# A change to a kernel

A Trainium2 kernel in raw Bass. Each change is traced through the code before it is run; then its result is given, and at the end why.

## The inputs

The reference program's inputs, by name, type and shape:

~~~text
x: float32 [4, 512, 256]
ctx_1024: float32 [4, 512, 256]
L0_ffn_kernel: bfloat16 [256, 256]
L0_ffn_input_scale: float32 [1]
L0_ffn_kernel_scale: float32 [1]
L0_ffn_bias: bfloat16 [256]
L1_xattn_Wq: float32 [256, 256]
L1_xattn_Wkv: float32 [512, 256]
L1_xattn_Wproj: float32 [256, 256]
L1_xattn_bproj: float32 [256]
L1_ffn_router_weight: float32 [8, 256]
L1_ffn_router_bias: float32 [8]
L1_ffn_gate_up_proj: float32 [8, 1024, 256]
L1_ffn_gate_up_proj_bias: float32 [8, 1024]
L1_ffn_down_proj: float32 [8, 256, 512]
L1_ffn_down_proj_bias: float32 [8, 256]
~~~

## The kernel

This version passes the check below. Parts that the changes do not touch are left out, as marked.

~~~python
from contextlib import ExitStack
import concourse.bass as bass
import numpy as np
from concourse import mybir
F32, F16, BF16, I32 = mybir.dt.float32, mybir.dt.float16, mybir.dt.bfloat16, mybir.dt.int32
ALU, ACT, AX = mybir.AluOpType, mybir.ActivationFunctionType, mybir.AxisListType
P = 128
B, S, D = 4, 512, 256
H, HD = 16, 16
T = S // P
KD = D // P
NT = B * T
E, I = 8, 512
IT = I // P
PAIRS = H // 2
HP = PAIRS // 2
HH = H // 2
QUADS = H // 4
RING = 3
ROW = 64
KR = 3 * HD
MR = KR + 2
WS = 16.0
LIMIT, EPS = 7.0, 1e-5
QSCALE = float(HD) ** -0.5
TOPK = 4
def need(eng, sem, value):
    if not (isinstance(value, int) and value <= 0):
        eng.wait_ge(sem, value)
def tables():
# ... lines 31 to 38 left out
    for name, s, decay in (("q", scale, gamma[None, :] ** within[:, None]),
                           ("k", 1.0 / scale, gamma[None, :] ** -within[:, None])):
        cos = np.repeat(np.cos(angle) * s, 2, axis=-1)
        sin = np.repeat(np.sin(angle) * s, 2, axis=-1) * np.tile(sign, HD // 2)
# ... lines 43 to 56 left out
    out["before"] = np.tile((np.arange(E)[None, :] < np.arange(E)[:, None]).astype(np.float32)[None], (P, 1, 1))
    return out
def xattn_ffn_moe_kernel(nc, t, out):
    dram = lambda name, shape, dt: nc.dram_tensor(name, shape, dt, kind="Internal").ap()
# ... lines 61 to 65 left out
    with ExitStack() as both:
        raw = both.enter_context(nc.sbuf_tensor("raw", [P, KD * 2 * I + IT * D], F32))
        raw_b = both.enter_context(nc.sbuf_tensor("raw_b", [P, 2, 8], F32))
        w_in = both.enter_context(nc.semaphore("w_in"))
# ... lines 70 to 72 left out
def load_expert(sp, t, raw, raw_b, w_in, e):
    gu = t["gate_up_t"].rearrange("e (k p) j -> e p k j", k=KD)[e]
    sp.dma_start(raw[:, 0:KD * 2 * I].rearrange("p (k j) -> p k j", k=KD), gu).then_inc(w_in, 16)
    dn = t["down_t"].rearrange("e (k p) d -> e p k d", k=IT)[e]
    sp.dma_start(raw[:, KD * 2 * I:].rearrange("p (k d) -> p k d", k=IT), dn).then_inc(w_in, 16)
    sp.dma_start(raw_b[:, 0, :], t["gate_up_bias_t"][e]).then_inc(w_in, 16)
def phase_a(nc, t, stack0_d, stack1_d, max_d, x_d, xt_d, load_w, raw):
    with ExitStack() as ctx:
        def sb(name, shape, dt=F32):
            return ctx.enter_context(nc.sbuf_tensor(name, shape, dt))
        def sem(name):
            return ctx.enter_context(nc.semaphore(name))
# ... lines 85 to 98 left out
        x_p, x_n = sb("x_p", [P, T, D]), sb("x_n", [P, T, D])
        bn6, mv, ve, rstd = sb("bn6", [P, T, 6]), sb("mv", [P, T, 2]), sb("ve", [P, T]), sb("rstd", [P, T])
        neg_mean, shift = sb("neg_mean", [P, T]), sb("shift", [P, T])
# ... lines 102 to 110 left out
        x_b, x_q, xq_t = sb("x_b", [P, T, D], BF16), sb("x_q", [P, T, D], BF16), sb("xq_t", [P, KD, S], BF16)
# ... lines 112 to 127 left out
        misc = ctx.enter_context(nc.psum_tensor("misc", [P, 2, 512], F32))
        sc = ctx.enter_context(nc.psum_tensor("sc", [P, 2, 512], F32))
        st = ctx.enter_context(nc.psum_tensor("st", [P, 2, 512], F32))
        pv = ctx.enter_context(nc.psum_tensor("pv", [P, 2, 512], F32))
# ... lines 132 to 143 left out
        ln_bn, ln_mv, ln_ve, ln_rs, ln_out = (sem(f"ln_{n}") for n in ("bn", "mv", "ve", "rs", "out"))
# ... lines 145 to 154 left out
        r_out, r_add = sem("r_out"), sem("r_add")
        quant = sem("quant")
        xq_tr, xq_cp = sem("xq_tr"), sem("xq_cp")
        ffn_mm, ffn_y, ffn_b, ffn_x = (sem(f"ffn_{n}") for n in ("mm", "y", "b", "x"))
# ... lines 159 to 176 left out
        pr_mm, pr_x = sem("pr_mm"), sem("pr_x")
        la_bn, la_mv, la_ve, la_rs, la_out = (sem(f"la_{n}") for n in ("bn", "mv", "ve", "rs", "out"))
        tr4, t4_hi, t4_lo = sem("tr4"), sem("t4_hi"), sem("t4_lo")
        x_out = sem("x_out")
        flat = lambda ap: ap.rearrange("p t d -> p (t d)")
        LAST = B - 1
        SLOTS = 2 * H
        def prep_plan(b):
# ... lines 185 to 191 left out
            for j in range(3):
                yield t["stats"][j], ("stats", b, j)
                yield t["stats"][j] + 2.4, ("root", b, j)
                yield t["stats"][j] + 3.8, ("normalise", b, j)
            yield t["rotate"], ("rotate", b, 0)
            for i, (half, w) in enumerate(TURN0):
                yield t["turn0"][i], ("turn0", b, (half, w))
                yield t["turn0"][i] + 1.1, ("turn0_high", b, (half, w))
                yield t["turn0"][i] + 1.8, ("turn0_low", b, (half, w))
            for half in range(2):
                yield t["stack0"][half], ("stack0", b, half)
# ... lines 203 to 232 left out
        def maxima_plan(b, half):
            first, last, rows = MAXIMA[half]
            n = 2 * HH
            for i in range(n):
                yield first + i * (last - first) / n, ("maxima", b, (half, i // T, i % T))
            yield rows, ("max_split", b, half)
            yield rows + 0.5, ("max_turn", b, half)
            yield rows + 1.2, ("max_copy", b, half)
        def attention_plan(b):
            for slot in range(SLOTS):
                time = ATT + SLOT * slot
                yield time, ("score", b, slot)
                yield time + 0.3, ("exp", b, slot)
                if slot % 2:
                    yield time + VALUES, ("values", b, slot // 2)
            for q in range(QUADS):
                for name, after in QUAD:
                    yield ATT + SLOT * 8 * (q + 1) + after, (name, b, q)
# ... lines 251 to 265 left out
        def all_steps():
            plans = [(QUANTISE_WEIGHTS, ("quantise_weights", 0, 0))]
            for b in range(B):
                for plan in (prep_plan(b), maxima_plan(b, 0), maxima_plan(b, 1), attention_plan(b), out_plan(b)):
                    plans += [(time + PERIOD * b, step) for time, step in plan]
            return [step for _, step in sorted(plans, key=lambda s: s[0])]
        BANKS = {"turn0": ("misc", 1), "state": ("misc", 1), "r_outs": ("misc", 1), "turn_q": ("misc", 2),
                 "linear": ("misc", 2), "turn3": ("misc", 1), "qk": ("misc", 1), "v": ("misc", 1),
                 "den": ("misc", 1), "den_turn": ("misc", 1), "o_proj": ("misc", 1), "turn4": ("misc", 1),
                 "r_scores": ("sc", 2), "maxima": ("sc", 2), "max_turn": ("sc", 1)}
        READ_IN = {"turn0": ("turn0_high", "turn0_low"), "state": ("state_sum",), "r_outs": ("r_add",),
# ... lines 277 to 281 left out
        def bank(name, arg, i=0):
            pair, n = bank_no[name, arg]
            return (misc if pair == "misc" else sc)[:, (n + i) % 2, :]
        def banks_free(planned):
            order, done = [], set()
            filled = {"misc": [None, None], "sc": [None, None]}
            def emit(step):
                if step in done:
                    return
                name, b, arg = step
                if name in BANKS:
# ... lines 293 to 300 left out
            for step in planned:
                emit(step)
            return order
        def run(steps):
            used = {"misc": 0, "sc": 0}
            for name, b, arg in banks_free(all_steps()):
                if name in BANKS:
                    pair, n = BANKS[name]
                    bank_no[name, arg] = (pair, used[pair])
                    used[pair] += n
                if name in steps:
                    steps[name](b, arg)
        block = ctx.enter_context(nc.Block())
        @block.sync
        def _(sp):
            n_const = [0]
            def const(dst, src):
                sp.dma_start(dst, src).then_inc(const_in, 16)
                n_const[0] += 1
            def load_x(b):
                sp.dma_start(x_p[:], t["x"].rearrange("(b t p) d -> b p t d", b=B, t=T)[b]).then_inc(x_in, 16)
            def load_ctx(b):
                for dst, name in ((ctx_n, "ctx"), (ctx_s, "ctx_swapped")):
                    sp.dma_start(dst[:], t[name].rearrange("(b t p) d -> b p t d", b=B, t=T)[b]).then_inc(ctx_in, 16)
            def load_ctx_t(b):
                sp.dma_start(ctx_t[:], t["ctx_t"].rearrange("(k p) (b n) -> b p k n", k=KD, b=B)[b]).then_inc(ctx_t_in, 16)
# ... lines 327 to 345 left out
            def to_stack():
                return [(w, par, j, (0, 0, 1)[j] if w == 0 else (0, 1, 0)[j])
                        for w in range(2) for par in range(2) for j in range(3)]
            def part(stack, w, hl, half, par):
                return stack[w, hl].rearrange("(f q r d) n -> f r d q n", f=2, q=HP, r=2)[half, par]
            def turn0_low(b, arg):
                half, w = arg
                if (half, w) == TURN0[0]:
                    need(sp, st0_in, b * 2 * 12 * 16)
                sp.wait_ge(t0_lo, b * 4 + TURN0.index(arg) + 1)
                for hl in range(2):
                    sp.dma_start(stack0_d[w, hl].rearrange("(f p) n -> f p n", f=2)[half],
                                 t0[w][hl][:, half, :]).then_inc(st0_out[half], 16)
            def stack0(b, half):
                sp.wait_ge(st0_out[half], (b + 1) * 4 * 16)
                need(sp, r_sc, b * 16 + half * 8)
                for w, par, j, hl in to_stack():
                    row = par * ROW + j * HD
                    dst = (sq0 if w == 0 else kz0)[row:row + HD]
                    sp.dma_start(dst, part(stack0_d, w, hl, half, par)).then_inc(st0_in, 16)
            def qk_low(b, n):
                if n == 0:
                    for half in range(2):
                        need(sp, st1_in[half], b * 12 * 16)
                w, half = 1 - n // 2, n % 2
                sp.wait_ge(qk_lo, b * 4 + n + 1)
                for hl in range(2):
                    sp.dma_start(stack1_d[w, hl].rearrange("(f p) n -> f p n", f=2)[half],
                                 t1[hl][:, half, :]).then_inc(st1_out[half], 16)
            def stack1(b, half):
                sp.wait_ge(st1_out[half], (b + 1) * 4 * 16)
                need(sp, s_mm, b * 64 - 32 + half * 32)
                for w, par, j, hl in to_stack():
                    row = par * ROW + j * HD
                    dst = (sq1 if w == 0 else kz1)[row:row + HD, half]
                    sp.dma_start(dst, part(stack1_d, w, hl, half, par)).then_inc(st1_in[half], 16)
            def max_copy(b, half):
                sp.wait_ge(m_cp, b * 2 + half + 1)
                need(sp, m_in[half], b * 32)
                sp.dma_start(max_d[half], max_t[:]).then_inc(m_out, 16)
                sp.wait_ge(m_out, (b * 2 + half + 1) * 16)
                need(sp, s_mm, b * 64 - 32 + half * 32)
                for par in range(2):
                    sp.dma_start(sq1[par * ROW + KR:par * ROW + MR, half],
                                 max_d[half].rearrange("(r l q) n -> r l q n", r=2, l=2)[par]).then_inc(m_in[half], 16)
            def next_ctx(b, _):
                sp.wait_ge(v0_lo, b + 1)
                sp.wait_ge(rot_k, (b + 1) * 2)
                sp.wait_ge(upd, (b + 1) * 2)
                if b < LAST:
                    load_ctx(b + 1)
            def next_ctx_t(b, _):
                if b < LAST:
                    sp.wait_ge(v_mm, (b + 1) * 2)
                    sp.wait_ge(qk_mm, b * 4 + 2)
                    load_ctx_t(b + 1)
            def next_x(b, _):
                sp.wait_ge(ffn_x, (b + 1) * 2)
                sp.dma_start(x_d.rearrange("(b t) p d -> b p t d", b=B)[b], x_p[:]).then_inc(x_mid, 16)
                if b < LAST:
                    sp.wait_ge(ln_out, (b + 1) * 3)
                    sp.wait_ge(x_mid, (b + 1) * 16)
                    load_x(b + 1)
                else:
                    sp.wait_ge(rot_q, B * 2)
                    sp.wait_ge(rot_k, B * 2)
                    load_w(sp, 0)
            def x_back_(b, _):
                sp.wait_ge(x_mid, (b + 1) * 16)
                if b == 0:
                    sp.wait_ge(w8_step, W8_STEPS)
                need(sp, x_out, b * 3 * 16)
                sp.dma_start(x_a[:], x_d.rearrange("(b t) p d -> b p t d", b=B)[b]).then_inc(x_back, 16)
            def out_store(b, _):
                sp.wait_ge(pr_x, (b + 1) * 2)
                sp.dma_start(x_d.rearrange("(b t) p d -> b p t d", b=B)[b], x_a[:]).then_inc(x_out, 16)
                sp.wait_ge(t4_lo, (b + 1) * 2)
                for hl in range(2):
                    sp.dma_start(xt_d[hl][b], x4[hl][:]).then_inc(x_out, 16)
            run({"turn0_low": turn0_low, "stack0": stack0, "qk_low": qk_low, "stack1": stack1, "max_copy": max_copy,
                 "next_ctx": next_ctx, "next_ctx_t": next_ctx_t, "next_x": next_x, "x_back": x_back_, "out_store": out_store})
            sp.wait_ge(x_out, B * 3 * 16)
        @block.gpsimd
        def _(pool):
            pool.memset(half_power[:], -0.5).then_inc(half_ok, 1)
            pool.wait_ge(half_ok, 1)
            def root(ve_t, nm_t, rs_t, sh_t, s_ve, s_rs, n):
                pool.wait_ge(s_ve, 2 * n)
                pool.tensor_tensor(rs_t[:], ve_t[:], half_power[:], ALU.pow).then_inc(s_rs, 1)
                pool.wait_ge(s_rs, 2 * n - 1)
                pool.tensor_tensor(sh_t[:], nm_t[:], rs_t[:], ALU.mult).then_inc(s_rs, 1)
            def root_(b, j):
                root(ve, neg_mean, rstd, shift, ln_ve, ln_rs, b * 3 + j + 1)
            def rotate_k(b, _):
                if isinstance(b, int) and b == 0:
# ... lines 441 to 444 left out
                for i in range(T):
                    pool.tensor_tensor(k_r[:, i], ctx_n[:, i], k_cos[:, i], ALU.mult)
                    ins = pool.tensor_tensor(ctx_s[:, i], ctx_s[:, i], k_sin[:, i], ALU.mult)
                ins.then_inc(rot_k, 1)
                pool.wait_ge(rot_k, b * 2 + 1)
                for i in range(T):
                    ins = pool.tensor_tensor(k_r[:, i], k_r[:, i], ctx_s[:, i], ALU.add)
                ins.then_inc(rot_k, 1)
            def split_ctx_low(b, _):
                pool.wait_ge(v0_hi, b + 1)
                for i in range(T):
                    ins = pool.tensor_tensor(v0[:, i, 1], ctx_n[:, i], v0[:, i, 0], ALU.subtract)
                ins.then_inc(v0_lo, 1)
            def r_low(b, arg):
                half, c = arg
                for g in range(2):
                    n = half * 8 + c * 2 + g
                    pool.wait_ge(r_hi, b * 16 + n + 1)
                    pool.tensor_tensor(rs[1][:, c % 2, 4 * g:4 * g + 4, :], rm[:, n % 2],
                                       rs[0][:, c % 2, 4 * g:4 * g + 4, :], ALU.subtract).then_inc(r_lo, 1)
            def den_spread_(b, q):
                n = b * QUADS + q
                pool.wait_ge(den_rec, n + 1)
                need(pool, den_turn, n)
                pool.tensor_copy(rden_rows[:].rearrange("p (a r) -> p a r", r=32),
                                 rden[:, :, None].to_broadcast([P, T * 4, 32])).then_inc(den_spread, 1)
            def root_a(b, _):
                root(ve_a, neg_mean_a, rstd_a, shift_a, la_ve, la_rs, b + 1)
            run({"root": root_, "rotate_k": rotate_k, "split_ctx_low": split_ctx_low, "r_low": r_low, "den_spread": den_spread_, "root_a": root_a})
        @block.scalar
        def _(act):
            def centre(x, dst, rs_, sh_, s_rs, s_out, n):
                act.wait_ge(s_rs, 2 * n)
                for i in range(T):
                    ins = act.activation(dst[:, i, :], x[:, i, :], ACT.Identity, bias=sh_[:, i:i + 1], scale=rs_[:, i:i + 1])
                ins.then_inc(s_out, 1)
            def normalise(b, j):
                if j == 0:
                    need(act, tr3, b * 2)
                if j == 1:
                    need(act, quant, b * QUANT_STEPS)
                if j == 2:
                    act.wait_ge(rot_q, (b + 1) * 2)
                centre(x_p, x_b if j == 1 else x_n, rstd, shift, ln_rs, ln_out, b * 3 + j + 1)
            def normalise_a(b, _):
                need(act, tr4, b * 2)
                centre(x_a, x_an, rstd_a, shift_a, la_rs, la_out, b + 1)
            def split_ctx(b, _):
                act.wait_ge(ctx_in, (b + 1) * 32)
                need(act, r_out, b * 8)
                act.activation(v0[:, :, 0], ctx_n[:], ACT.Copy).then_inc(v0_hi, 1)
            def turn0_high(b, arg):
                half, w = arg
                if (half, w) == TURN0[0]:
                    need(act, st0_out[0], b * 4 * 16)
                    need(act, st0_out[1], b * 4 * 16)
                    need(act, r_out, b * 8)
                act.wait_ge(tr0, b * 4 + TURN0.index(arg) + 1)
                act.activation(t0[w][0][:, half, :], bank("turn0", arg), ACT.Copy).then_inc(t0_hi, 1)
            def state_low(b, half):
                act.wait_ge(state_ok, (b * 2 + half + 1) * 5)
                need(act, r_out, b * 8 - 4 + half * 4)
                act.activation(state_s[0][:, half], state[:], ACT.Copy).then_inc(state_hi, 1)
            def r_high(b, arg):
                half, c = arg
                for g in range(2):
                    n = half * 8 + c * 2 + g
                    act.wait_ge(r_mask, b * 16 + n + 1)
                    need(act, r_out, b * 8 + half * 4 + c - 1)
                    act.activation(rs[0][:, c % 2, 4 * g:4 * g + 4, :], rm[:, n % 2], ACT.Copy).then_inc(r_hi, 1)
            def linear_scale(b, _):
                for u in range(2):
                    n = b * 2 + u + 1
                    act.wait_ge(ffn_mm, n)
                    need(act, ffn_b, n - 1)
                    act.activation(y_a[:].rearrange("p t d -> p (t d)"), bank("linear", 0, u), ACT.Copy,
                                   scale=s_both[:, 0:1]).then_inc(ffn_y, 1)
            def turn3_take(b, k):
                act.wait_ge(tr3, b * 2 + k + 1)
                need(act, qk_mm, b * 4)
                act.activation(x3[:, k, :], bank("turn3", k), ACT.Copy).then_inc(t3_ok, 1)
            def qk_high(b, n):
                act.wait_ge(qk_mm, b * 4 + n + 1)
                need(act, st1_out[n % 2], (b * 4 + 2 * (n // 2)) * 16)
                act.activation(t1[0][:, n % 2, :], bank("qk", n), ACT.Copy).then_inc(qk_hi, 1)
            def v_take(b, u):
                act.wait_ge(v_mm, b * 2 + u + 1)
                need(act, pv_mm, (b - 1) * SLOTS // 2)
                act.activation(v1[b % 2][:, 2 * u:2 * u + 2, :, 0:HD],
                               bank("v", u).rearrange("p (t h d) -> p t h d", t=2, h=H),
                               ACT.Copy).then_inc(v_ok, 1)
            def exp(b, slot):
                n = b * SLOTS + slot
                for i in range(2):
                    act.wait_ge(s_mm, 2 * n + i + 1)
                    if i == 0:
                        need(act, pv_mm, n // 2 - RING + 1)
                    act.activation(p32[:, n // 2 % RING, 2 * (n % 2) + i, :], st[:, i, :], ACT.Exp, scale=QSCALE).then_inc(s_exp, 1)
            def o_take_(b, q):
                act.wait_ge(pv_mm, b * SLOTS // 2 + 4 * (q + 1))
                need(act, o_norm, b * QUADS + q - 1)
                act.activation(o_raw[:, q % 2, :], pv[:, q % 2, :], ACT.Copy).then_inc(o_take, 1)
            def turn4_high(b, k):
                act.wait_ge(tr4, b * 2 + k + 1)
                need(act, x_out, b * 3 * 16)
                act.activation(x4[0][:, k, :], bank("turn4", k), ACT.Copy).then_inc(t4_hi, 1)
            run({"normalise": normalise, "normalise_a": normalise_a, "split_ctx": split_ctx, "turn0_high": turn0_high, "state_low": state_low, "r_high": r_high,
                 "linear_scale": linear_scale, "turn3_take": turn3_take, "qk_high": qk_high, "v_take": v_take, "exp": exp, "o_take": o_take_, "turn4_high": turn4_high})
        @block.vector
        def _(dve):
            def steps(sem_):
                count = [0]
                def done(ins):
                    count[0] += 1
                    ins.then_inc(sem_, 1)
                    dve.wait_ge(sem_, count[0])
                return done, count
            def to_e4m3(v, m, dst, done):
                done(dve.tensor_scalar(m.bitcast(I32), v.bitcast(I32), 0x7F800000, None, ALU.bitwise_and))
                done(dve.tensor_scalar(m, m, 2.0 ** -6, 1.5 * 2.0 ** 20, ALU.max, ALU.mult))
                done(dve.tensor_tensor(v, v, m, ALU.add))
                done(dve.tensor_tensor(v, v, m, ALU.subtract))
                done(dve.tensor_scalar(m, v, 1.1 * 2.0 ** 119, 0.0, ALU.mult, ALU.mult))
                return dve.tensor_tensor(dst, v, m, ALU.add)
            dve.memset(kz1[:], 1.0).then_inc(ones_ok, 1)
            for i in range(2):
                dve.memset(v1[i][:, :, :, HD:2 * HD], 1.0).then_inc(const_ok, 1)
            def quantise_weights(b, _):
                dve.wait_ge(masks_in, 3 * 16)
                dve.tensor_copy(ident16[:], ident[:]).then_inc(const_ok, 1)
                dve.tensor_copy(ident_bf[:], ident[:]).then_inc(const_ok, 1)
                dve.wait_ge(const_in, N_CONST * 16)
                done, count = steps(w8_step)
                dve.reciprocal(r_in[:], s_in[:])
                dve.tensor_tensor(s_both[:], s_in[:], s_k[:], ALU.mult)
                done(dve.reciprocal(r_k[:], s_k[:]))
                done(dve.tensor_scalar(w8a, w8_raw[:].rearrange("p k d -> p (k d)"), r_k[:, 0:1], None, ALU.mult))
                done(to_e4m3(w8a, w8b, w8[:].rearrange("p k d -> p (k d)"), done))
                assert count[0] == W8_STEPS
            def variance(x, bn6_, mv_, ve_, nm_, s_bn, s_mv, s_ve, n):
                for i in range(T):
                    ins = dve.bn_stats(bn6_[:, i, :], x[:, i, :])
                ins.then_inc(s_bn, 1)
                dve.wait_ge(s_bn, n)
                for i in range(T):
                    ins = dve.bn_aggr(mv_[:, i, :], bn6_[:, i, :])
                ins.then_inc(s_mv, 1)
                dve.wait_ge(s_mv, n)
                dve.tensor_scalar(ve_[:], mv_[:, :, 1], EPS, None, ALU.add).then_inc(s_ve, 1)
                dve.tensor_scalar(nm_[:], mv_[:, :, 0], -1.0, None, ALU.mult).then_inc(s_ve, 1)
            def stats(b, j):
                n = b * 3 + j
                need(dve, ln_out, n)
                if j == 0:
                    dve.wait_ge(x_in, (b + 1) * 16)
                if j == 1:
                    dve.wait_ge(r_add, (b + 1) * 8)
                if j == 2:
                    dve.wait_ge(ffn_x, (b + 1) * 2)
                variance(x_p, bn6, mv, ve, neg_mean, ln_bn, ln_mv, ln_ve, n + 1)
            def rotate(b, _):
                if isinstance(b, int) and b == 0:
                    dve.wait_ge(q_table_in, 2 * 16)
                dve.wait_ge(ln_out, b * 3 + 1)
                need(dve, tr0, b * 4)
                need(dve, quant, b * QUANT_STEPS)
                two = lambda a: a[:].rearrange("p t (i two) -> p (t i) two", two=2)
                dve.tensor_tensor(q_r[:], x_n[:], q_cos[:], ALU.mult)
                for i in range(2):
                    ins = dve.tensor_tensor(two(q_s)[:, :, i], two(x_n)[:, :, 1 - i], two(q_sin)[:, :, i], ALU.mult)
                ins.then_inc(rot_q, 1)
                dve.wait_ge(rot_q, b * 2 + 1)
                dve.tensor_tensor(q_r[:], q_r[:], q_s[:], ALU.add).then_inc(rot_q, 1)
            def turn0_low(b, arg):
                half, w = arg
                dve.wait_ge(t0_hi, b * 4 + TURN0.index(arg) + 1)
                dve.tensor_tensor(t0[w][1][:, half, :], bank("turn0", arg), t0[w][0][:, half, :],
                                  ALU.subtract).then_inc(t0_lo, 1)
            def state_sum(b, half):
                n = (b * 2 + half) * 5
                dve.wait_ge(upd, b * 2 + half + 1)
                need(dve, state_hi, b * 2 + half)
                need(dve, state_lo, b * 2 + half)
                u = bank("state", half).rearrange("p (c n) -> p c n", c=T)
                dve.tensor_tensor(state[:, 0], u[:, 0], chunk_decay[:, half], ALU.mult).then_inc(state_ok, 1)
                for c in range(1, T - 1):
                    dve.wait_ge(state_ok, n + 2 * c - 1)
                    dve.tensor_tensor(state[:, c], u[:, c], state[:, c - 1], ALU.add).then_inc(state_ok, 1)
                    dve.wait_ge(state_ok, n + 2 * c)
                    dve.tensor_tensor(state[:, c], state[:, c], chunk_decay[:, half], ALU.mult).then_inc(state_ok, 1)
            def state_low(b, half):
                dve.wait_ge(state_hi, b * 2 + half + 1)
                dve.tensor_tensor(state_s[1][:, half], state[:], state_s[0][:, half], ALU.subtract).then_inc(state_lo, 1)
            def r_mask_(b, arg):
                half, c = arg
                for g in range(2):
                    n = half * 8 + c * 2 + g
                    dve.wait_ge(r_sc, b * 16 + n + 1)
                    need(dve, r_hi, b * 16 + n - 1)
                    need(dve, r_lo, b * 16 + n - 1)
                    dve.tensor_tensor(rm[:, n % 2], bank("r_scores", arg, g).rearrange("p (h n) -> p h n", h=4),
                                      causal[:, None, :].to_broadcast([P, 4, P]), ALU.mult).then_inc(r_mask, 1)
            def r_add_(b, arg):
                half, c = arg
                dve.wait_ge(r_out, b * 8 + half * 4 + c + 1)
                xs = x_p[:, c, half * P:(half + 1) * P]
                dve.tensor_tensor(xs, bank("r_outs", arg)[:, 0:P], xs, ALU.add).then_inc(r_add, 1)
            def quantise(b, i):
                count = [(0, 3, 5)[i]]
                def done(ins):
                    count[0] += 1
                    ins.then_inc(quant, 1)
                    dve.wait_ge(quant, b * QUANT_STEPS + count[0])
                v, m = flat(qa[:]), flat(qb[:])
                if i == 0:
                    dve.wait_ge(ln_out, b * 3 + 2)
                    dve.wait_ge(tr0, (b + 1) * 4)
                    done(dve.tensor_scalar(v, flat(x_b[:]), r_in[:, 0:1], None, ALU.mult))
                    done(dve.tensor_scalar(m.bitcast(I32), v.bitcast(I32), 0x7F800000, None, ALU.bitwise_and))
                    done(dve.tensor_scalar(m, m, 2.0 ** -6, 1.5 * 2.0 ** 20, ALU.max, ALU.mult))
                if i == 1:
                    done(dve.tensor_tensor(v, v, m, ALU.add))
                    done(dve.tensor_tensor(v, v, m, ALU.subtract))
                if i == 2:
                    done(dve.tensor_scalar(m, v, 1.1 * 2.0 ** 119, 0.0, ALU.mult, ALU.mult))
                    need(dve, xq_tr, b * 2)
                    done(dve.tensor_tensor(flat(x_q[:]), v, m, ALU.add))
                    assert count[0] == QUANT_STEPS
            def copy_q(b, _):
                for k in range(KD):
                    dve.wait_ge(xq_tr, b * 2 + k + 1)
                    need(dve, ffn_mm, b * 2)
                    dve.tensor_copy(xq_t[:, k, :], bank("turn_q", 0, k)[:, 0:256].bitcast(BF16)).then_inc(xq_cp, 1)
            def linear_add(b, _):
                for u in range(2):
                    n = b * 2 + u + 1
                    dve.wait_ge(ffn_y, n)
                    need(dve, ffn_x, n - 1)
                    dve.tensor_tensor(y_b[:], y_a[:], bias0[:, None, :].to_broadcast([P, 2, D]),
                                      ALU.add).then_inc(ffn_b, 1)
                    dve.wait_ge(ffn_b, n)
                    xs = x_p[:, 2 * u:2 * u + 2, :]
                    dve.tensor_tensor(xs, xs, y_b[:], ALU.add).then_inc(ffn_x, 1)
            def qk_low(b, n):
                dve.wait_ge(qk_hi, b * 4 + n + 1)
                dve.tensor_tensor(t1[1][:, n % 2, :], bank("qk", n), t1[0][:, n % 2, :],
                                  ALU.subtract).then_inc(qk_lo, 1)
            def maxima(b, arg):
                half, pair, qt = arg
                if pair == 0 and qt == 0:
                    need(dve, m_16, b * 4 + half * 2)
                n = b * 32 + half * 16 + pair * T + qt + 1
                dve.wait_ge(m_sc, n)
                dve.tensor_reduce(neg_max[:, qt, :, pair], sc[:], AX.X, ALU.max, negate=True).then_inc(m_max, 1)
            def max_split(b, half):
                dve.wait_ge(m_max, b * 32 + half * 16 + 16)
                need(dve, m_tr, b * 2 + half)
                dve.tensor_copy(max16[:, :, :, 0, :], neg_max[:]).then_inc(m_16, 1)
                dve.wait_ge(m_16, b * 4 + half * 2 + 1)
                dve.tensor_tensor(max16[:, :, :, 1, :], neg_max[:], max16[:, :, :, 0, :],
                                  ALU.subtract).then_inc(m_16, 1)
            def max_copy(b, half):
                dve.wait_ge(m_tr, b * 2 + half + 1)
                need(dve, m_out, (b * 2 + half) * 16)
                dve.tensor_copy(max_t[:], bank("max_turn", half)[0:4 * HP, 0:256].bitcast(F16)).then_inc(m_cp, 1)
            def den_rec_(b, q):
                n = b * QUADS + q
                dve.wait_ge(den_mm, n + 1)
                need(dve, den_spread, n)
                dve.reciprocal(rden[:], bank("den", q)[:, 0:T * 4]).then_inc(den_rec, 1)
            def o_norm_(b, q):
                dve.wait_ge(den_turn, b * QUADS + q + 1)
                need(dve, pr_mm, b * 2)
                dve.tensor_tensor(o_t[:, q, :], bank("den_turn", q), o_raw[:, q % 2, :], ALU.mult).then_inc(o_norm, 1)
            def x_bias_(b, _):
                dve.wait_ge(x_back, (b + 1) * 16)
                dve.tensor_tensor(x_a[:], x_a[:], biasp[:, None, :].to_broadcast([P, T, D]), ALU.add).then_inc(x_bias, 1)
            def o_add(b, u):
                dve.wait_ge(x_bias, b + 1)
                dve.wait_ge(pr_mm, b * 2 + u + 1)
                xs = x_a[:, 2 * u:2 * u + 2, :].rearrange("p t d -> p (t d)")
                dve.tensor_tensor(xs, bank("o_proj", u), xs, ALU.add).then_inc(pr_x, 1)
            def stats_a(b, _):
                need(dve, la_out, b)
                dve.wait_ge(pr_x, (b + 1) * 2)
                variance(x_a, bn6_a, mv_a, ve_a, neg_mean_a, la_bn, la_mv, la_ve, b + 1)
            def turn4_low(b, k):
                dve.wait_ge(t4_hi, b * 2 + k + 1)
                dve.tensor_tensor(x4[1][:, k, :], bank("turn4", k), x4[0][:, k, :], ALU.subtract).then_inc(t4_lo, 1)
            run({"quantise_weights": quantise_weights,
                 "stats": stats, "rotate": rotate, "turn0_low": turn0_low,
                 "state_sum": state_sum, "state_low": state_low, "r_mask": r_mask_, "r_add": r_add_,
                 "quantise": quantise, "copy_q": copy_q, "linear_add": linear_add,
                 "qk_low": qk_low, "maxima": maxima, "max_split": max_split, "max_copy": max_copy,
                 "den_rec": den_rec_, "o_norm": o_norm_, "x_bias": x_bias_, "o_add": o_add,
                 "stats_a": stats_a, "turn4_low": turn4_low})
        @block.tensor
        def _(pe):
            pe.wait_ge(masks_in, 3 * 16)
            def quantise_weights(b, _):
                pe.wait_ge(const_ok, CONSTS)
                pe.wait_ge(w8_step, W8_STEPS)
            THREE = ((0, 0), (0, 1), (1, 0))
            read = {"misc": [None, None], "sc": [None, None]}
            def take(name, arg, read_by, i=0):
                last = read[bank_no[name, arg][0]]
                if last[0] is not None:
                    pe.wait_ge(*last[0])
                last[:] = [last[1], read_by]
                return bank(name, arg, i)
            def turn(to, src, col):
                for i in range(T):
                    ins = pe.transpose(to[:, i * P:(i + 1) * P], src[:, i, col * P:(col + 1) * P], ident[:])
                return ins
            def turn0(b, arg):
                half, w = arg
                to = take("turn0", arg, (t0_lo, b * 4 + TURN0.index(arg) + 1))
                pe.wait_ge(rot_q if w == 0 else rot_k, (b + 1) * 2)
                turn(to, q_r if w == 0 else k_r, half).then_inc(tr0, 1)
            def state_(b, half):
                to = take("state", half, (state_ok, (b * 2 + half) * 5 + 5))
                pe.wait_ge(rot_k, (b + 1) * 2)
                for c in range(T - 1):
                    cols = slice(half * P, (half + 1) * P)
                    ins = pe.matmul(to[:, c * P:(c + 1) * P], k_r[:, c, cols], ctx_n[:, c, cols],
                                    start=True, stop=True)
                ins.then_inc(upd, 1)
# ... lines 772 to 807 left out
            def turn_q(b, _):
                pe.wait_ge(quant, (b + 1) * QUANT_STEPS)
                for k in range(KD):
                    to = take("turn_q", 0, (xq_cp, b * 2 + k + 1), k)
                    for i in range(T):
                        ins = pe.transpose(to[:, i * 64:(i + 1) * 64].bitcast(BF16), x_q[:, i, k * P:(k + 1) * P],
                                           ident_bf[:])
                    ins.then_inc(xq_tr, 1)
            def linear(b, _):
                for u in range(2):
                    to = take("linear", 0, (ffn_y, b * 2 + u + 1), u)
                    pe.wait_ge(xq_cp, (b + 1) * 2)
                    for i in range(2):
                        tok = slice((2 * u + i) * P, (2 * u + i + 1) * P)
                        for k in range(KD):
                            ins = pe.matmul(to[:, i * D:(i + 1) * D], xq_t[:, k, tok], w8[:, k, :],
                                            start=(k == 0), stop=(k == KD - 1))
                    ins.then_inc(ffn_mm, 1)
            def turn3(b, k):
                to = take("turn3", k, (t3_ok, b * 2 + k + 1))
                pe.wait_ge(ln_out, (b + 1) * 3)
                turn(to, x_n, k).then_inc(tr3, 1)
            def qk(b, n):
                w, m = 1 - n // 2, n % 2
                to = take("qk", n, (qk_lo, b * 4 + n + 1))
                pe.wait_ge(*((t3_ok, (b + 1) * 2) if w == 0 else (ctx_t_in, (b + 1) * 16)))
                src, wt = (x3, wq) if w == 0 else (ctx_t, wkv)
                if b == 0:
                    pe.wait_ge(w_raw_in, 2 * 16)
                for k in range(KD):
                    ins = pe.matmul(to, wt[:, k, m * P:(m + 1) * P], src[:, k, :],
                                    start=(k == 0), stop=(k == KD - 1))
                ins.then_inc(qk_mm, 1)
            def v(b, u):
                to = take("v", u, (v_ok, b * 2 + u + 1))
                pe.wait_ge(ctx_t_in, (b + 1) * 16)
                if b == 0:
                    pe.wait_ge(w_raw_in, 2 * 16)
                for i in range(2):
                    tok = slice((2 * u + i) * P, (2 * u + i + 1) * P)
                    for k in range(KD):
                        ins = pe.matmul(to[:, i * D:(i + 1) * D], ctx_t[:, k, tok], wkv[:, k, D:2 * D],
                                        start=(k == 0), stop=(k == KD - 1))
                ins.then_inc(v_mm, 1)
            def maxima(b, arg):
                half, pair, qt = arg
                if pair == 0 and qt == 0:
                    pe.wait_ge(st1_in[half], (b + 1) * 12 * 16)
                n = b * 32 + half * 16 + pair * T + qt + 1
                for par in range(2):
                    rows = slice(par * ROW, par * ROW + KR)
                    to = take("maxima", arg, (m_max, n), par)
                    ins = pe.matmul(to, sq1[rows, half, pair, qt * P:(qt + 1) * P], kz1[rows, half, pair, :],
                                    start=True, stop=True)
                ins.then_inc(m_sc, 1)
            def max_turn(b, half):
                to = take("max_turn", half, (m_cp, b * 2 + half + 1))
                pe.wait_ge(m_16, b * 4 + half * 2 + 2)
                for qt in range(T):
                    ins = pe.transpose(to[0:4 * HP, qt * 64:(qt + 1) * 64].bitcast(F16),
                                       max16[:, qt].rearrange("p r l q -> p (r l q)"), ident16[:])
                ins.then_inc(m_tr, 1)
            def score(b, slot):
                q, kt, pair = slot // 8, slot % 8 // 2, slot % 2
                half, pair, n = q // 2, q % 2 * 2 + pair, b * SLOTS + slot
                if slot % 16 == 0:
                    pe.wait_ge(m_in[half], (b + 1) * 32)
                for par in range(2):
                    need(pe, s_exp, 2 * n + par - 1)
                    rows = slice(par * ROW, par * ROW + MR)
                    pe.matmul(st[:, par, :], kz1[rows, half, pair, kt * P:(kt + 1) * P],
                              sq1[rows, half, pair, :], start=True, stop=True).then_inc(s_mm, 1)
# ... lines 880 to 892 left out
            def den(b, q):
                to = take("den", q, (den_rec, b * QUADS + q + 1))
                pe.wait_ge(o_take, b * QUADS + q + 1)
                for qt in range(T):
                    ins = pe.matmul(to[:, 4 * qt:4 * qt + 4], o_raw[:, q % 2, qt * P:(qt + 1) * P], pick[:],
                                    start=True, stop=True)
                ins.then_inc(den_mm, 1)
            def den_turn_(b, q):
                to = take("den_turn", q, (o_norm, b * QUADS + q + 1))
                pe.wait_ge(den_spread, b * QUADS + q + 1)
                for qt in range(T):
                    ins = pe.transpose(to[:, qt * P:(qt + 1) * P], rden_rows[:, qt * P:(qt + 1) * P], ident[:])
                ins.then_inc(den_turn, 1)
            def o_proj(b, u):
                to = take("o_proj", u, (pr_x, b * 2 + u + 1))
                pe.wait_ge(o_norm, (b + 1) * QUADS)
                for i in range(2):
                    tok = slice((2 * u + i) * P, (2 * u + i + 1) * P)
                    for q in range(QUADS):
                        ins = pe.matmul(to[:, i * D:(i + 1) * D], o_t[:, q, tok], wp[:, q, :],
                                        start=(q == 0), stop=(q == QUADS - 1))
                ins.then_inc(pr_mm, 1)
            def turn4(b, k):
                to = take("turn4", k, (t4_lo, b * 2 + k + 1))
                pe.wait_ge(la_out, b + 1)
                turn(to, x_an, k).then_inc(tr4, 1)
# ... lines 919 to 923 left out
PERIOD, SLOT, ATT = 100.0, 3.0, 105.0
TURN0 = ((0, 1), (1, 1), (0, 0), (1, 0))
PREP = dict(rotate_k=-8.0, split_ctx=-2.0, v=(30.0, 33.0), stats=(0.0, 44.0, 59.0), rotate=6.0,
# ... lines 927 to 929 left out
MAXIMA = ((78.0, 100.0, 101.0), (107.0, 148.0, 149.0))
VALUES = 3.0
QUAD = (("o_take", 2.0), ("den", 3.0), ("den_rec", 4.0), ("den_spread", 4.5), ("den_turn", 5.5), ("o_norm", 7.0))
OUT = dict(x_back=190.0, x_bias=195.0, o_proj=(210.0, 213.0), stats_a=218.0, turn4=224.0)
QUANTISE_WEIGHTS = 24.0
N_CONST = 7
CONSTS = 4
W8_STEPS = 8
QUANT_STEPS = 7
def phase_m(nc, t, out, x_d, xt_d, raw, raw_b, w_in, load_w):
    with ExitStack() as ctx:
        def sb(name, shape, dt=F32):
            return ctx.enter_context(nc.sbuf_tensor(name, shape, dt))
        def sem(name):
            return ctx.enter_context(nc.semaphore(name))
        N = B * S
        CH = N // 512
        U = CH * IT
        GU, DN = KD * 2 * I, IT * D
        WSTEP = 1024
        WP = (GU + DN) // WSTEP
        LAG = 2
        PE_LAG = 3
        x_all = sb("x_all", [P, NT, D])
        xt = [sb(f"xt{i}", [P, B, KD, S], F16) for i in range(2)]
        ident, before = sb("ident_m", [P, P]), sb("before", [P, E, E])
# ... lines 956 to 969 left out
        gu_ps = ctx.enter_context(nc.psum_tensor("gu_ps", [P, 4, 512], F32))
        dn_ps = ctx.enter_context(nc.psum_tensor("dn_ps", [P, 4, 512], F32))
# ... lines 972 to 987 left out
        N_CONST_M = 5
        def moe(run_expert):
            def emit(engine, loop=True):
                for k in range(2):
                    run_expert(k, k, False)
                if loop:
                    with engine.Fori(1, E // 2 - 1) as i:
                        for k in range(2):
                            run_expert(2 * i + k, k, False)
                else:
                    for e in range(2, E - 2):
                        run_expert(e, e % 2, False)
                for k in range(2):
                    run_expert(E - 2 + k, k, k == 1)
            return emit
        block = ctx.enter_context(nc.Block())
        @block.sync
# ... lines 1005 to 1014 left out
            def after(e):
                sp.wait_ge(w_lo, (e + 1) * WP)
                sp.wait_ge(w_bias, (e + 1) * 2)
            def expert(e, k, last):
                if not last:
                    after(e)
                    load_w(sp, e + 1)
# ... lines 1022 to 1027 left out
        def pieces():
            return [slice(i * WSTEP, (i + 1) * WSTEP) for i in range(WP)]
        @block.scalar
        def _(act):
            def split(e, k, i):
                if i == 0:
                    act.wait_ge(w_in, (e + 1) * 3 * 16)
                    need(act, dn_mm, (e - 1) * U)
                act.activation(w[k][0][:, pieces()[i]], raw[:, pieces()[i]], ACT.Copy, scale=WS).then_inc(w_hi, 1)
            def unit(e, k, u):
                n = e * U + u
                act.wait_ge(gate_ok, n + 1)
                need(act, prod_ok, n - 1)
                act.activation(glu[:, u % 2, :], gate[:, u % 2, :], ACT.Gelu_apprx_sigmoid,
                               scale=1 / WS).then_inc(glu_ok, 1)
                act.wait_ge(prod_ok, n + 1)
                need(act, dn_mm, n - 3)
                act.activation(h16[0][:, u % 4, :], prod[:, u % 2, :], ACT.Copy).then_inc(h_hi, 1)
# ... lines 1046 to 1053 left out
            def expert(e, k, last):
                for u in range(U):
                    if not last and u in SPLIT_AT:
                        split(e + 1, 1 - k, SPLIT_AT.index(u))
                    if u + LAG < U:
                        unit(e, k, u + LAG)
                    elif not last:
                        unit(e + 1, 1 - k, u + LAG - U)
            moe(expert)(act)
        @block.gpsimd
        def _(pool):
            def unit(e, k, u):
                n = e * U + u
                pool.wait_ge(h_hi, n + 1)
                pool.tensor_tensor(h16[1][:, u % 4, :], prod[:, u % 2, :], h16[0][:, u % 4, :],
                                   ALU.subtract).then_inc(h_lo, 1)
            for u in range(LAG):
                unit(0, 0, u)
            def expert(e, k, last):
                for u in range(U):
                    if u + LAG < U:
                        unit(e, k, u + LAG)
                    elif not last:
                        unit(e + 1, 1 - k, u + LAG - U)
            moe(expert)(pool)
        @block.vector
        def _(dve):
            count = [0]
            def done(ins):
                count[0] += 1
                ins.then_inc(rt, 1)
                dve.wait_ge(rt, count[0])
            def split(e, k, i):
                dve.wait_ge(w_hi, e * WP + i + 1)
                dve.scalar_tensor_tensor(w[k][1][:, pieces()[i]], raw[:, pieces()[i]], WS, w[k][0][:, pieces()[i]],
                                         ALU.mult, ALU.subtract).then_inc(w_lo, 1)
                if i == 0:
                    need(dve, up_ok, (e - 1) * U)
                    dve.tensor_scalar(bias16[:, k, 0:4], raw_b[:, 0, 0:4], WS, None, ALU.mult).then_inc(w_bias, 1)
                    dve.tensor_scalar(bias16[:, k, 4:8], raw_b[:, 0, 4:8], WS, WS, ALU.mult, ALU.add).then_inc(w_bias, 1)
                    if not (isinstance(e, int) and e == 0):
                        take_share(e, k)
            def take_share(e, k):
                dve.tensor_copy(share[:, k:k + 1, :], scaled[:, bass.ds(e, 1), :]).then_inc(w_share, 1)
            def unit(e, k, u):
# ... lines 1099 to 1113 left out
                dve.scalar_tensor_tensor(prod[:, u % 2, :], up[:, u % 2, :], WS * (1 - LIMIT), glu[:, u % 2, :],
                                         ALU.max, ALU.mult).then_inc(prod_ok, 1)
            def collect(e, k, c):
                dve.wait_ge(dn_mm, e * U + IT * (c + 1))
                if c == 0:
                    dve.wait_ge(w_share, e + 1)
                    need(dve, dn_x, e * NT)
                for i in range(4):
                    tile = 4 * c + i
                    xs = x_all[:, tile, :]
                    dve.scalar_tensor_tensor(xs, dn_ps[:, 2 * (c % 2) + i // 2, (i % 2) * D:(i % 2 + 1) * D],
                                             share[:, k, tile:tile + 1], xs, ALU.mult, ALU.add).then_inc(dn_x, 1)
            for i in range(WP):
                split(0, 0, i)
            dve.wait_ge(wr_hi, 1)
            dve.scalar_tensor_tensor(wr[1][:], wr_raw[:], WS, wr[0][:], ALU.mult, ALU.subtract).then_inc(wr_lo, 1)
            for u in range(LAG):
                unit(0, 0, u)
# ... lines 1132 to 1165 left out
            def expert(e, k, last):
                for u in range(U):
                    if not last and u in SPLIT_AT:
                        split(e + 1, 1 - k, SPLIT_AT.index(u))
                    if u + LAG < U:
                        unit(e, k, u + LAG)
                    elif not last:
                        unit(e + 1, 1 - k, u + LAG - U)
                    if u % IT == IT - 1:
                        collect(e, k, u // IT)
            moe(expert)(dve)
        @block.tensor
        def _(pe):
            THREE = ((0, 0), (0, 1), (1, 0))
# ... lines 1180 to 1237 left out
            def expert(e, k, last):
                for u in range(U):
                    if u + PE_LAG < U:
                        gate_up(e, k, u + PE_LAG)
                    elif not last:
                        gate_up(e + 1, 1 - k, u + PE_LAG - U)
                    down(e, k, u)
            moe(expert)(pe)
RT_SUB, RT_STEPS = 8, 13
SPLIT_AT = [3, 6, 9]
_INS = ["x", "ctx", "ctx_swapped", "ctx_t", "L0_ffn_kernel", "L0_ffn_input_scale", "L0_ffn_kernel_scale",
        "L0_ffn_bias", "wq_t", "wkv_t", "wp_quads", "L1_xattn_bproj", "wr_t", "L1_ffn_router_bias", "gate_up_t",
        "gate_up_bias_t", "down_t", "L1_ffn_down_proj_bias"]
def kernel(**inputs):
# ... lines 1252 to 1270 left out
    aps = {name: nc.dram_tensor(f"in_{name}", v.shape, mybir.dt.from_np(v.dtype), kind="ExternalInput").ap()
           for name, v in arrays.items()}
    out = nc.dram_tensor("out", (B * S, D), F32, kind="ExternalOutput").ap()
# ... lines 1274 to 1277 left out
~~~

## The check

Each version is built for the chip and then run in the instruction-level simulator with its race detector on. The run must end, and the outputs must be finite and agree with the reference within bounds. A version can fail by a data race, a semaphore race, a deadlock, NaN or inf, wrong values, a read of memory that it has not written, or a refusal by the build. The simulator fills memory that was never written with NaN and refuses most reads of bytes that still belong to an earlier tile.

## Change 1, to the kernel above

~~~diff
--- before.py
+++ after.py
@@ -479,13 +479,13 @@
                     ins = act.activation(dst[:, i, :], x[:, i, :], ACT.Identity, bias=sh_[:, i:i + 1], scale=rs_[:, i:i + 1])
                 ins.then_inc(s_out, 1)
             def normalise(b, j):
+                if j == 1:
+                    return
                 if j == 0:
                     need(act, tr3, b * 2)
-                if j == 1:
-                    need(act, quant, b * QUANT_STEPS)
                 if j == 2:
                     act.wait_ge(rot_q, (b + 1) * 2)
-                centre(x_p, x_b if j == 1 else x_n, rstd, shift, ln_rs, ln_out, b * 3 + j + 1)
+                centre(x_p, x_n, rstd, shift, ln_rs, ln_out, b * 3 + j + 1)
             def normalise_a(b, _):
                 need(act, tr4, b * 2)
                 centre(x_a, x_an, rstd_a, shift_a, la_rs, la_out, b + 1)
@@ -595,6 +595,7 @@
             def stats(b, j):
                 n = b * 3 + j
                 need(dve, ln_out, n)
+                need(dve, ln_rs, 2 * n)
                 if j == 0:
                     dve.wait_ge(x_in, (b + 1) * 16)
                 if j == 1:
@@ -602,6 +603,14 @@
                 if j == 2:
                     dve.wait_ge(ffn_x, (b + 1) * 2)
                 variance(x_p, bn6, mv, ve, neg_mean, ln_bn, ln_mv, ln_ve, n + 1)
+            def normalise(b, j):
+                if j == 1:
+                    n = b * 3 + j + 1
+                    dve.wait_ge(ln_rs, 2 * n - 1)
+                    for i in range(T):
+                        ins = dve.tensor_scalar(x_b[:, i, :], x_p[:, i, :], mv[:, i, 0:1], rstd[:, i:i + 1],
+                                                ALU.subtract, ALU.mult)
+                    ins.then_inc(ln_out, 1)
             def rotate(b, _):
                 if isinstance(b, int) and b == 0:
                     dve.wait_ge(q_table_in, 2 * 16)
@@ -732,7 +741,7 @@
                 dve.wait_ge(t4_hi, b * 2 + k + 1)
                 dve.tensor_tensor(x4[1][:, k, :], bank("turn4", k), x4[0][:, k, :], ALU.subtract).then_inc(t4_lo, 1)
             run({"quantise_weights": quantise_weights,
-                 "stats": stats, "rotate": rotate, "turn0_low": turn0_low,
+                 "stats": stats, "normalise": normalise, "rotate": rotate, "turn0_low": turn0_low,
                  "state_sum": state_sum, "state_low": state_low, "r_mask": r_mask_, "r_add": r_add_,
                  "quantise": quantise, "copy_q": copy_q, "linear_add": linear_add,
                  "qk_low": qk_low, "maxima": maxima, "max_split": max_split, "max_copy": max_copy,
~~~

### Trace

1. The diff, hunk by hunk.
 - ACT `normalise`: returns at once for j=1. It drops `need(act, quant, b * QUANT_STEPS)` and the write of `x_b`. j=0 and j=2 still write `x_n` and increment `ln_out`.
 - DVE `stats`: adds `need(dve, ln_rs, 2 * n)`.
 - DVE `normalise`: new. For j=1 it waits `ln_rs` at 2n-1, then runs four `tensor_scalar` from `x_p`, `mv`, `rstd` into `x_b`; the last increments `ln_out`.
 - DVE `run` table: gains `"normalise"`. No buffer, PSUM bank or shape is added.

2. Who produces `ln_out` now? For b=0: ACT gives 1 (j=0), DVE gives 2 (j=1), ACT gives 3 (j=2). For b=1: 4, 5, 6; for b=3: 10, 11, 12. Two engines share one semaphore, so can the increments come out of order and let a wait pass on the wrong one?
 - DVE's 2 follows ACT's 1: `stats(0, 1)` holds `need(dve, ln_out, n)` with n=1 and stands earlier on the DVE queue, at 44.0 against 47.8.
 - ACT's 3 follows DVE's 2: `centre` waits `ln_rs` 6. Pool's pow for n=3 waits `ln_ve` 6, which `stats(0, 2)` supplies after waiting `ln_out` 2.
 - ACT's 4 follows 3 through `stats(1, 0)`, n=3. For the last batch, 11 follows `stats(3, 1)` waiting 10, and 12 follows `stats(3, 2)` waiting 11.
 Each increment is causally behind the one before, so any value names exactly one set of finished instructions. Readers ask for `b * 3 + 1` (rotate), `b * 3 + 2` (quantise) and `(b + 1) * 3` (turn3, load of `x_p`), each matching its producer.

3. The wait `dve.wait_ge(ln_rs, 2 * n - 1)`: is `rstd` complete there? In DVE's function n = b*3+2, so for b=0 the wait is 3. Pool's `root` for the same n: the pow into `rs_t` raises `ln_rs` from 2 to 3, then pool waits 3, and the multiply raises it to 4. So 3 means the pow finished. For b=1, n=5 and the wait is 9; for b=3, n=11 and the wait is 21. Only pool increments `ln_rs`, and each increment follows a wait on the one before. The value can already be 4 without harm, since the multiply only reads `rstd` and writes `shift`.

4. `mv[:, i, 0:1]` as the first scalar: written by `bn_aggr` on the same engine. The Trainium skill says that on VectorE program order alone does not make a read after write safe, pointer scalars being a measured case. Here `variance` has `dve.wait_ge(s_mv, n)` after the last `bn_aggr`, which carries the increment. The Vector queue is strict FIFO, and the two `tensor_scalar` that follow also stand between. Field 0 is the mean, as `neg_mean` is made from `mv_[:, :, 0]`.

5. DVE now finishes j=1 without waiting for pool's multiply. Does the next `stats` overwrite something pool is still reading? The multiply reads `neg_mean` and `rstd`; formerly ACT's wait on 2n covered it through `ln_out`. In `stats(0, 2)`, n=2, the new line waits `ln_rs` 4, which is that multiply. So `ve` and `neg_mean` are free before `variance` rewrites them. The same wait precedes the next `ln_ve`, so pool's next pow cannot overwrite `rstd` under the multiply, and the two `shift` writes are ordered. At n=0 `need` emits nothing; at b=3, j=2, n=11 it waits 22, equal to the count after eleven roots.

6. Pool's pow for j=2 overwrites `rstd`, which DVE's four instructions read. It waits `ln_ve` 6 (b=0). DVE raises that after `stats(0, 2)` has waited `ln_out` 2, the completion of the last `tensor_scalar`, which follows the other three on the FIFO queue. The rewrite of `mv` lies behind the same wait.

7. `x_p` under the new reader. Earlier writes by `r_add` are closed by `dve.wait_ge(r_add, (b + 1) * 8)` in `stats(b, 1)`. The later write in `linear_add` depends on `ffn_y`, hence on quantise, which waits `ln_out` 3b+2. The reload in `next_x` waits `ln_out` (b+1)*3, later still.

8. The removed wait on `quant`: it kept ACT from rewriting `x_b` before the previous batch's quantise had read it. Writer and reader now sit on DVE, and `quantise(b-1, 0)` ends its read with `done`, which waits on `quant` on that same queue; `rotate(b)` also waits b*7 before normalise. The new write is behind both. The forward direction: `quantise(b, 0)` waits `ln_out` 3b+2 before reading `x_b`, so the same-engine dependency has its semaphore.

9. Did ACT lean on its old j=1 waits elsewhere? `normalise` j=2 has its own `rot_q` wait before rewriting `x_n`. `linear_scale` waits `ffn_mm` and `ffn_b`; `turn0_high`, `r_high`, `state_low`, `qk_high` and `v_take` each name their producers and the consumers of the previous data. `centre` for j=2 reads `x_p` behind `ln_rs`, whose chain passes `stats` and its `ffn_x` wait. Nothing printed loses its guard.

10. Can DVE block itself? On its queue normalise j=1 sits at 47.8+100b and must precede `quantise(b, 0)`, which waits for its increment. The quantise times are in the left-out part of `prep_plan`/PREP. In the earlier version the same planned list put normalise on another engine, so the printed lines do not settle this order; a plan sorted by data flow would put quantise after it. The wait on pool is for `root` at stats+2.4, before stats+3.8. Pool's earlier work, such as `den_spread` for q=0 of the batch before at 33.5, depends on `den_rec` at 33.0, itself earlier on DVE. No printed cycle appears. `banks_free` is partly left out, but normalise and quantise are not entries of BANKS.

11. Operands: two [P, 1] pointer scalars, both F32 in SBUF, so they satisfy the shared-dtype rule; one fp32 tensor input, bf16 output in SBUF. There are four instructions of 256 columns covering t=0..3, so all of `x_b` is written.

12. Values: (x - mean) * rstd against x*rstd + (-mean*rstd). The algebra is equal; only fp32 rounding differs before bf16, so a few elements may flip a bf16 or e4m3 step. The bounds are not printed.

13. Weighing: no fault is found. The riskiest new access is `variance` rewriting `neg_mean` while pool's j=1 multiply reads it, closed by `need(dve, ln_rs, 2 * n)`. The shared `ln_out` is next, closed by the chain in step 2. What remains open is the unprinted position of quantise. The forecast is that the version will pass.

Verdict before the run: it passes the check (chance of passing: 90 in 100).

### Result

The version passed the check.

## Why change 1 passed

A near version failed with a data race:

~~~text
RaceCondition: Single-core race (core 0)
WRITE(neg_mean) without proper synchronization with prior op READ(neg_mean) which is Pool instruction #42, but this WRITE is only synchronized with Pool instructions through #41.
Prior Instruction I-596 :  PL TensorTensor wait:S[ln_rs]>=3 out=[dt.float32@shift_set:[[4, 128], [1, 4]]] in=[dt.float32@neg_mean_set:[[4, 128], [1, 4]], dt.float32@rstd_set:[[4, 128], [1, 4]]] op=AluOpType.mult  update:S[ln_rs]++1
[cut]
~~~

From that version to this one:

~~~diff
--- before.py
+++ after.py
@@ -596,4 +596,5 @@
                 n = b * 3 + j
                 need(dve, ln_out, n)
+                need(dve, ln_rs, 2 * n)
                 if j == 0:
                     dve.wait_ge(x_in, (b + 1) * 16)
~~~

The tightest place is `neg_mean`. Pool's `root` raises `ln_rs` twice per round: to 2n-1 after the pow into `rs_t`, to 2n after the multiply that reads `nm_t` and writes `sh_t`. The new DVE `normalise` needs only `rstd`, so it waits `2 * n - 1` and then increments `ln_out`. Before the change ACT's `centre` produced that increment after `act.wait_ge(s_rs, 2 * n)`, so `need(dve, ln_out, n)` in `stats` also implied that the multiply was done. Now, for j=2, it no longer does.

The added `need(dve, ln_rs, 2 * n)` restores this: `stats(0, 2)` has n=2 and waits 4, the multiply of the j=1 round, before `variance` rewrites `neg_mean`.

The near version lacks exactly that line. Its message names a WRITE of `neg_mean` ordered only through Pool #41, against Pool #42, a multiply that waits `S[ln_rs]>=3` and reads `neg_mean_set`. The value 3 is `2 * n - 1` for n=2, the round of `stats(0, 1)`; the writer is then the `nm_` write in `stats(0, 2)` (likely; the message cuts off before naming it). The rule, that a write must be ordered after the earlier read, comes from the message; the counts come from the code.

On a chip. No chip run of this version is shown, and a pass in the simulator leaves that open.

The trace in hindsight. The forecast was right. Step 5 decided it: it found that DVE finishes j=1 without the multiply and that `ln_rs` 4 closes the gap; the near version's race confirms that. Step 2's chain for the two producers of `ln_out` recounts correctly. Step 4 holds too: `dve.wait_ge(s_mv, n)` orders the read of `mv`, and the two `tensor_scalar` do stand between. 

Step 10 left the place of `quantise` open, its times being unprinted, and leaned on "a plan sorted by data flow"; the run's end settles that no deadlock arises. Step 12's rounding doubt is settled for the check's inputs.

To carry over. When a consumer moves to another engine and waits for an earlier count than before, check which later overwrite relied on its completion to cover the remaining reads of the producer's round, here pool's read of `neg_mean`.
